# First version of a fused pre-LayerNorm attention and top-2 MoE block in raw Bass, with hand-counted semaphores, a two-slot PSUM ring and overlaid SBUF arenas

A Trainium2 kernel in raw Bass, reviewed for correctness before it was run.

## The reference

~~~python
import numpy as np
import jax
import jax.numpy as jnp
def _softmax(x, axis=-1):
    return jax.nn.softmax(x, axis=axis)
def _gelu(x):
    return jax.nn.gelu(x, approximate=True)
def _silu(x):
    return jax.nn.silu(x)
def _sigmoid(x):
    return jax.nn.sigmoid(x)
def _layernorm(x, axis=-1, eps=1e-05):
    m = jnp.mean(x, axis=axis, keepdims=True)
    v = jnp.var(x, axis=axis, keepdims=True)
    return (x - m) / jnp.sqrt(v + eps)
def _scatter_add(tgt, idx, src, axis=0):
    return tgt.at[idx].add(src)
def _segment_sum(src, seg, n):
    return jax.ops.segment_sum(src, seg, n)
kernel_name = 'mk_seq_preln_d1_jaxref_r4_16c52b'
def setup_inputs(seed: int=0):
    np.random.seed(seed)
    _w = jnp.asarray
    def _L0_attn_setup():
        import jax, jax.numpy as jnp
        import numpy as np
        B, N, D = (2, 512, 256)
        H, DH = (16, 64)
        SOFTCLAMP = 50.0
        SCALE = DH ** (-0.5)
        key = jax.random.key(seed)
        ks = jax.random.split(key, 5)
        std = D ** (-0.5)
        return {'x': jax.random.normal(ks[0], (B, N, D), dtype=jnp.float32), 'Wq': jax.random.normal(ks[1], (H * DH, D), dtype=jnp.float32) * std, 'Wk': jax.random.normal(ks[2], (H * DH, D), dtype=jnp.float32) * std, 'Wv': jax.random.normal(ks[3], (H * DH, D), dtype=jnp.float32) * std, 'Wo': jax.random.normal(ks[4], (D, H * DH), dtype=jnp.float32) * std}
    _L0_attn_in = _L0_attn_setup()
    def _L0_ffn_setup():
        import jax, jax.numpy as jnp
        import numpy as np
        D, FF, E, K = (256, 256, 8, 2)
        B, S = (4, 256)
        def _gelu(x):
            return jax.nn.gelu(x, approximate=False)
        key = jax.random.key(seed)
        ks = jax.random.split(key, 12)
        s = 0.02
        return {'x': jax.random.normal(ks[0], (B, S, D), jnp.float32), 'gate_w': jax.random.normal(ks[1], (D, E), jnp.float32) * s, 'gate_b': jnp.zeros((E,), jnp.float32), 'sw1': jax.random.normal(ks[2], (D, FF), jnp.float32) * s, 'sb1': jnp.zeros((FF,), jnp.float32), 'sw2': jax.random.normal(ks[3], (FF, D), jnp.float32) * s, 'sb2': jnp.zeros((D,), jnp.float32), 'w1': jax.random.normal(ks[4], (E, D, FF), jnp.float32) * s, 'b1': jnp.zeros((E, FF), jnp.float32), 'w2': jax.random.normal(ks[5], (E, FF, D), jnp.float32) * s, 'b2': jnp.zeros((E, D), jnp.float32)}
    _L0_ffn_in = _L0_ffn_setup()
    _d = {'L0_attn_x': _L0_attn_in['x'], 'L0_attn_Wq': _L0_attn_in['Wq'], 'L0_attn_Wk': _L0_attn_in['Wk'], 'L0_attn_Wv': _L0_attn_in['Wv'], 'L0_attn_Wo': _L0_attn_in['Wo'], 'L0_ffn_gate_w': _L0_ffn_in['gate_w'], 'L0_ffn_gate_b': _L0_ffn_in['gate_b'], 'L0_ffn_sw1': _L0_ffn_in['sw1'], 'L0_ffn_sb1': _L0_ffn_in['sb1'], 'L0_ffn_sw2': _L0_ffn_in['sw2'], 'L0_ffn_sb2': _L0_ffn_in['sb2'], 'L0_ffn_w1': _L0_ffn_in['w1'], 'L0_ffn_b1': _L0_ffn_in['b1'], 'L0_ffn_w2': _L0_ffn_in['w2'], 'L0_ffn_b2': _L0_ffn_in['b2']}
    _x0 = _d['L0_attn_x']
    _d['L0_attn_x'] = jax.random.normal(jax.random.fold_in(jax.random.key(seed), 1), (16, 512, 256), dtype=_x0.dtype)
    del _x0
    return _d
def reference(L0_attn_x, L0_attn_Wq, L0_attn_Wk, L0_attn_Wv, L0_attn_Wo, L0_ffn_gate_w, L0_ffn_gate_b, L0_ffn_sw1, L0_ffn_sb1, L0_ffn_sw2, L0_ffn_sb2, L0_ffn_w1, L0_ffn_b1, L0_ffn_w2, L0_ffn_b2):
    def _L0_attn_ref(x, Wq, Wk, Wv, Wo):
        import jax, jax.numpy as jnp
        import numpy as np
        B, N, D = (2, 512, 256)
        H, DH = (16, 64)
        SOFTCLAMP = 50.0
        SCALE = DH ** (-0.5)
        b, n, _ = x.shape
        q = jnp.einsum('bnd,fd->bnf', x, Wq).reshape(b, n, H, DH).transpose(0, 2, 1, 3)
        k = jnp.einsum('bnd,fd->bnf', x, Wk).reshape(b, n, H, DH).transpose(0, 2, 1, 3)
        v = jnp.einsum('bnd,fd->bnf', x, Wv).reshape(b, n, H, DH).transpose(0, 2, 1, 3)
        sim = jnp.einsum('bhid,bhjd->bhij', q, k) * SCALE
        sim = SOFTCLAMP * jnp.tanh(sim / SOFTCLAMP)
        causal = jnp.tril(jnp.ones((n, n), dtype=bool))
        sim = jnp.where(causal, sim, jnp.finfo(sim.dtype).min)
        attn = jax.nn.softmax(sim, axis=-1)
        out = jnp.einsum('bhij,bhjd->bhid', attn, v)
        out = out.transpose(0, 2, 1, 3).reshape(b, n, H * DH)
        return jnp.einsum('bnf,df->bnd', out, Wo)
    def _L0_ffn_ref(x, gate_w, gate_b, sw1, sb1, sw2, sb2, w1, b1, w2, b2):
        import jax, jax.numpy as jnp
        import numpy as np
        D, FF, E, K = (256, 256, 8, 2)
        B, S = (4, 256)
        def _gelu(x):
            return jax.nn.gelu(x, approximate=False)
        Bb, Ss, Dm = x.shape
        t = x.reshape(-1, Dm)
        T = t.shape[0]
        shared = _gelu(t @ sw1 + sb1) @ sw2 + sb2
        probs = jax.nn.softmax(t @ gate_w + gate_b, axis=-1)
        topk_p, topk_i = jax.lax.top_k(probs, K)
        combine = jnp.zeros((T, E), t.dtype).at[jnp.arange(T)[:, None], topk_i].set(topk_p)
        h = _gelu(jnp.einsum('td,edf->etf', t, w1) + b1[:, None, :])
        y = jnp.einsum('etf,efd->etd', h, w2) + b2[:, None, :]
        routed = jnp.einsum('te,etd->td', combine, y)
        return (routed + shared).reshape(Bb, Ss, Dm)
    x = L0_attn_x
    x = x + _L0_attn_ref(_layernorm(x, axis=-1), L0_attn_Wq, L0_attn_Wk, L0_attn_Wv, L0_attn_Wo)
    x = x + _L0_ffn_ref(_layernorm(x, axis=-1), L0_ffn_gate_w, L0_ffn_gate_b, L0_ffn_sw1, L0_ffn_sb1, L0_ffn_sw2, L0_ffn_sb2, L0_ffn_w1, L0_ffn_b1, L0_ffn_w2, L0_ffn_b2)
    return x
_drawn_inputs = setup_inputs
def setup_inputs(seed=0):
    import zlib
    import numpy as np
    out = dict(_drawn_inputs(seed))
    spreads = {'L0_ffn_gate_b': (0.0, 0.521),
     'L0_ffn_sb1': (0.0, 0.536),
     'L0_ffn_sb2': (0.0, 0.1),
     'L0_ffn_b1': (0.0, 0.8),
     'L0_ffn_b2': (0.0, 0.332)}
    factors = {'L0_ffn_w1': 4.301, 'L0_ffn_w2': 4.011}
    for name, (base, spread) in spreads.items():
        noise = np.random.default_rng([zlib.crc32(name.encode()), seed]).standard_normal(out[name].shape)
        drawn = base * np.exp(spread * noise) if base else spread * noise
        out[name] = jnp.asarray(drawn.astype(out[name].dtype))
    for name, factor in factors.items():
        out[name] = (out[name] * factor).astype(out[name].dtype)
    return out
~~~

## The kernel

A first version; none has passed the check yet.

The kernel keeps all weights resident in SBUF as high and low float32r halves and runs 16 sequences through one hardware loop per engine. Scores, QKV projections, transposes, gate logits and expert hidden layers pass through a two-slot PSUM ring that ScalarE or VectorE empties. GpSimd applies the causal mask and sums the keys, and the next sequence's LayerNorm, Q, K and V are prepared during the current one. Scratch buffers of the attention, gate and expert phases share one SBUF arena, and counted semaphores separate the phases.

~~~python
from contextlib import ExitStack
import concourse.bass as bass
from concourse import mybir
F32 = mybir.dt.float32
F32R = mybir.dt.float32r
I32 = mybir.dt.int32
ALU = mybir.AluOpType
ACT = mybir.ActivationFunctionType
AX = mybir.AxisListType
P = 128
D = 256
DC = D // P
NSEQ, N = 16, 512
NT = N // P
H, DH = 16, 64
PAIRS = H // 2
HD = H * DH
HALF = HD // 2
FF = 256
FC = FF // P
E = 8
NE = E + 1
SOFTCLAMP = 50.0
SCALE = DH ** -0.5
EPS = 1e-5
RSQRT_GUESS = float(0x5F3759DF)
NEWTON = 3
LN_STEPS = 4 + 3 * NEWTON
SCORE_UNITS = [[(0, 0)], [(1, 0), (3, N - P)], [(2, 0)]]
UNIT_COLS = [N, N, N // 2]
UNIT_AT = [0, 2 * N, 4 * N]
PROB_COLS = 5 * N
def ring_plan():
    units = []
    for p in range(PAIRS):
        units += [("scores", p, u) for u in range(3)]
        if p + 1 < PAIRS:
            units.append(("qk", p + 1, 0))
        else:
            units.append(("turn1", 0, 0))
        if p == PAIRS // 2:
            units += [("v", 1, 0), ("v", 1, 1)]
    units += [("qk", 0, 0), ("v", 0, 0), ("v", 0, 1), ("turn2", 0, 0), ("gate", 0, 0)]
    units += [("hidden", e, 0) for e in range(NE)]
    return units
RING = ring_plan()
EMPTIED_BY_ACT = ("scores", "v", "hidden")
RING_FIRST = 4
ACT_FIRST = DVE_FIRST = 2
ACT_TURN = sum(k[0] in EMPTIED_BY_ACT for k in RING)
DVE_TURN = len(RING) - ACT_TURN
assert len(RING) % 2 == 0 and RING_FIRST % 2 == 0
def emptied(n):
    by_act = sum(k[0] in EMPTIED_BY_ACT for k in RING[:n + 1])
    return by_act, n + 1 - by_act
def block_program(nc, x, wqT, wkT, wvT, woT, gate_w, gate_b_rows, w1s, w1, w2s, w2,
                  b1_cols, b2_twice, sb2_cols, out):
    with ExitStack() as ctx:
        def sb(name, shape, dt=F32, stack=ctx):
            return stack.enter_context(nc.sbuf_tensor(name, shape, dt))
        def ps(name, shape):
            return ctx.enter_context(nc.psum_tensor(name, shape, F32))
        def sem(name):
            return ctx.enter_context(nc.semaphore(name))
        w_qk = [sb(f"w_qk{s}", [P, 2, DC, HD], F32R) for s in ("h", "l")]
        w_v = [sb(f"w_v{s}", [P, DC, HD], F32R) for s in ("h", "l")]
        w_o = [sb(f"w_o{s}", [P, PAIRS, D], F32R) for s in ("h", "l")]
        w_1 = [sb(f"w_1{s}", [P, NE, DC, FF], F32R) for s in ("h", "l")]
        w_2 = [sb(f"w_2{s}", [P, NE, FC, D], F32R) for s in ("h", "l")]
        w_g = [sb(f"w_g{s}", [P, DC, E], F32R) for s in ("h", "l")]
        b_2 = [sb(f"b_2{s}", [2 * E, D], F32R) for s in ("h", "l")]
        pick = sb("pick", [2 * E, E, P], F32R)
        b1c = sb("b1c", [P, NE, FC])
        sb2c = sb("sb2c", [P, DC])
        gate_b = sb("gate_b", [P, E])
        ident = sb("ident", [P, P])
        ones = sb("ones", [P, DH])
        lower = sb("lower", [P, E, E])
        x_next = sb("x_next", [P, NT, D])
        x_res = sb("x_res", [P, NT, D])
        xnT = [sb(f"xnT{s}", [P, DC, N], F32R) for s in ("h", "l")]
        qkT = [sb(f"qkT{s}", [P, 2, N], F32R) for s in ("h", "l")]
        v = sb("v", [P, NT, HALF])
        stats = sb("stats", [P, NT, 6])
        mean_var = sb("mean_var", [P, NT, 2])
        var_eps = sb("var_eps", [P, NT, 1])
        minus_half = sb("minus_half", [P, NT, 1])
        rstd = sb("rstd", [P, NT, 1])
        newton = sb("newton", [P, NT, 1])
        logit = sb("logit", [P, NT, E])
        row1 = sb("row1", [P, NT, 1])
        prob8 = sb("prob8", [P, NT, E])
        combine = sb("combine", [P, NT, E])
        combine2 = sb("combine2", [P, NT, 2 * E], F32R)
        with ExitStack() as arena:
            prob = [sb(f"prob{k}", [P, PROB_COLS], F32, arena) for k in range(2)]
            key_sum = sb("key_sum", [P, 2, N - P], F32, arena)
            recip = sb("recip", [P, N], F32, arena)
            o_norm = sb("o_norm", [P, N], F32, arena)
            oT = [sb(f"oT{s}", [P, N], F32R, arena) for s in ("h", "l")]
        with ExitStack() as arena:
            attnT = sb("attnT", [P, DC, N], F32, arena)
        with ExitStack() as arena:
            hT = [[sb(f"hT{k}{s}", [P, FC, N], F32R, arena) for s in ("h", "l")] for k in range(2)]
            gelu = sb("gelu", [P, FC, N], F32, arena)
            x2T = [sb(f"x2T{s}", [P, DC, N], F32R, arena) for s in ("h", "l")]
            combineT = sb("combineT", [2 * E, N], F32R, arena)
        with ExitStack() as arena:
            yT = sb("yT", [P, DC, N], F32, arena)
        with ExitStack() as arena:
            stage = [sb(f"stage{k}", [P, 2048], F32, arena) for k in range(3)]
            small = sb("small", [P, DC * E], F32, arena)
            small2 = sb("small2", [2 * E, D], F32, arena)
            pick_f = sb("pick_f", [2 * E, E, P], F32, arena)
        with ExitStack() as arena:
            sb("under_compare", [P, 4 * N], F32, arena)
            greater = sb("greater", [P, NT, E, E], F32, arena)
            equal = sb("equal", [P, NT, E, E], F32, arena)
        ring = [ps(f"ring{k}", [P, 2, N]) for k in range(2)]
        acc = ps("acc", [P, 2, N])
        bank_o = ps("bank_o", [P, N])
        bank_d = ps("bank_d", [P, N])
        small_loaded = sem("small_loaded")
        stage_loaded = [sem(f"stage_loaded{k}") for k in range(3)]
        hi_split = sem("hi_split")
        lo_split = sem("lo_split")
        const_ready = sem("const_ready")
        xnext_loaded = sem("xnext_loaded")
        xres_loaded = sem("xres_loaded")
        stored = sem("stored")
        ring_full = sem("ring_full")
        act_emptied = sem("act_emptied")
        dve_emptied = sem("dve_emptied")
        turn_hi = sem("turn_hi")
        exp_done = sem("exp_done")
        masked = sem("masked")
        sum_steps = sem("sum_steps")
        den_done = sem("den_done")
        o_steps = sem("o_steps")
        attn_done = sem("attn_done")
        attn_copied = sem("attn_copied")
        turned_attn = sem("turned_attn")
        x1_ready = sem("x1_ready")
        ln_steps = sem("ln_steps")
        xn_ready = sem("xn_ready")
        gate_steps = sem("gate_steps")
        gate_exp = sem("gate_exp")
        turned_gate = sem("turned_gate")
        combine_ready = sem("combine_ready")
        spread = sem("spread")
        h_steps = sem("h_steps")
        y_done = sem("y_done")
        acc_done = sem("acc_done")
        y_copied = sem("y_copied")
        turned_y = sem("turned_y")
        out_ready = sem("out_ready")
        pieces = [
            ([(wqT.rearrange("(c p) f -> p c f", p=P), 0, 2048)], [w[:, 0] for w in w_qk], (DC, HD)),
            ([(wkT.rearrange("(c p) f -> p c f", p=P), 0, 2048)], [w[:, 1] for w in w_qk], (DC, HD)),
            ([(wvT.rearrange("(c p) f -> p c f", p=P), 0, 2048)], [w[:, :] for w in w_v], (DC, HD)),
            ([(woT.rearrange("(k p) d -> p k d", p=P), 0, 2048)], [w[:, :] for w in w_o], (PAIRS, D)),
        ]
        for shared, routed, dst in ((w1s, w1, w_1), (w2s, w2, w_2)):
            one = DC * FF
            pieces.append((
                [(shared.rearrange("(c p) f -> p c f", p=P), 0, one),
                 (routed[0:2].rearrange("e (c p) f -> p (e c) f", p=P), one, 3 * one)],
                [w[:, 0:3].rearrange("p e c f -> p (e c) f") for w in dst], (3 * DC, FF)))
            for e0 in (2, 5):
                pieces.append((
                    [(routed[e0:e0 + 3].rearrange("e (c p) f -> p (e c) f", p=P), 0, 3 * one)],
                    [w[:, e0 + 1:e0 + 4].rearrange("p e c f -> p (e c) f") for w in dst], (3 * DC, FF)))
        NPIECES = len(pieces)
        NPARTS = [0, 0, 0]
        piece_loaded = []
        for k, (srcs, _, _) in enumerate(pieces):
            NPARTS[k % 3] += len(srcs)
            piece_loaded.append(16 * NPARTS[k % 3])
        def staged(k):
            (a, b) = pieces[k][2]
            return stage[k % 3][:, 0:a * b].rearrange("p (a b) -> p a b", a=a)
        x_tiles = x.rearrange("s (t p) d -> s p t d", p=P)
        out_tiles = out.rearrange("s (t p) d -> s p t d", p=P)
        block = ctx.enter_context(nc.Block())
        @block.sync
        def _(sp):
            sp.dma_start(x_next[:, :, :], x_tiles[0]).then_inc(xnext_loaded, 16)
            for k, (srcs, _, _) in enumerate(pieces):
                if k == 3:
                    sp.dma_start(small[:, :], gate_w.rearrange("(c p) e -> p c e", p=P)).then_inc(small_loaded, 16)
                    sp.dma_start(small2[:, :], b2_twice).then_inc(small_loaded, 16)
                    sp.dma_start(b1c[:, :, :], b1_cols).then_inc(small_loaded, 16)
                    sp.dma_start(sb2c[:, :], sb2_cols).then_inc(small_loaded, 16)
                    sp.dma_start(gate_b[:, :], gate_b_rows).then_inc(small_loaded, 16)
                if k >= 3:
                    sp.wait_ge(lo_split, k - 2)
                for src, a, b in srcs:
                    dst = stage[k % 3][:, a:b].rearrange("p (a b) -> p a b", b=src.shape[2])
                    sp.dma_start(dst, src).then_inc(stage_loaded[k % 3], 16)
            sp.wait_ge(ring_full, 1)
            with sp.Fori(0, NSEQ) as i:
                sp.dma_start(x_next[:, :, :], x_tiles[(i + 1) % NSEQ]).then_inc(xnext_loaded, 16)
                sp.wait_ge(out_ready, i)
                sp.dma_start(x_res[:, :, :], x_tiles[i]).then_inc(xres_loaded, 16)
                sp.wait_ge(out_ready, i + 1)
                sp.dma_start(out_tiles[i], x_next[:, :, :]).then_inc(stored, 16)
                stores = sp.snap(i * 16 + 16)
                sp.wait_ge(xnext_loaded, 16)
                sp.wait_ge(stored, stores)
        @block.gpsimd
        def _(pool):
            nc.gpsimd.memset(ident[:, :], 0.0)
            nc.gpsimd.memset(ones[:, :], 1.0)
            nc.gpsimd.memset(lower[:, :, :], 1.0)
            nc.gpsimd.memset(pick_f[:, :, :], 0.0).then_inc(const_ready, 1)
            pool.wait_ge(const_ready, 1)
            nc.gpsimd.affine_select(out=ident[:, :], in_=ident[:, :], compare_op=ALU.not_equal, fill=1.0,
                                    base=0, pattern=[[-1, P]], channel_multiplier=1)
            nc.gpsimd.affine_select(out=lower[:, :, :], in_=lower[:, :, :], compare_op=ALU.is_gt, fill=0.0,
                                    base=0, pattern=[[1, E], [-1, E]], channel_multiplier=0)
            nc.gpsimd.affine_select(out=pick_f[:, :, :], in_=pick_f[:, :, :], compare_op=ALU.not_equal,
                                    fill=1.0, base=0, pattern=[[-1, E], [0, P]],
                                    channel_multiplier=1).then_inc(const_ready, 1)
            pool.wait_ge(const_ready, 2)
            nc.gpsimd.affine_select(out=pick_f[:, :, :], in_=pick_f[:, :, :], compare_op=ALU.not_equal,
                                    fill=1.0, base=-E, pattern=[[-1, E], [0, P]],
                                    channel_multiplier=1).then_inc(const_ready, 1)
            with pool.Fori(0, NSEQ) as i:
                for p in range(PAIRS):
                    pb = prob[p % 2]
                    for u in range(3):
                        w = UNIT_COLS[u]
                        tiles = pb[:, UNIT_AT[u]:UNIT_AT[u] + 2 * w].rearrange("p (h q) -> p h q", h=2)
                        exps = pool.snap(i * 24 + (3 * p + u + 1))
                        pool.wait_ge(const_ready, 3)
                        pool.wait_ge(exp_done, exps)
                        for _, at in SCORE_UNITS[u]:
                            diag = tiles[:, :, at:at + P]
                            last = nc.gpsimd.affine_select(out=diag, in_=diag, compare_op=ALU.is_ge, fill=0.0,
                                                           base=0, pattern=[[0, 2], [1, P]],
                                                           channel_multiplier=-1)
                        last.then_inc(masked, 1)
                    t0 = pb[:, 0:2 * N].rearrange("p (h q) -> p h q", h=2)
                    t13 = pb[:, 2 * N:4 * N].rearrange("p (h q) -> p h q", h=2)
                    t2 = pb[:, 4 * N:5 * N].rearrange("p (h q) -> p h q", h=2)
                    pool.wait_ge(masked, i * 24 + 3 * p + 3)
                    pool.wait_ge(den_done, i * 8 + p)
                    nc.gpsimd.tensor_tensor(key_sum[:, :, :], t0[:, :, P:N], t13[:, :, 0:N - P],
                                            ALU.add).then_inc(sum_steps, 1)
                    pool.wait_ge(sum_steps, i * 24 + 3 * p + 1)
                    nc.gpsimd.tensor_tensor(key_sum[:, :, P:], key_sum[:, :, P:], t2[:, :, :],
                                            ALU.add).then_inc(sum_steps, 1)
                    pool.wait_ge(sum_steps, i * 24 + 3 * p + 2)
                    nc.gpsimd.tensor_tensor(key_sum[:, :, 2 * P:], key_sum[:, :, 2 * P:], t13[:, :, N - P:],
                                            ALU.add).then_inc(sum_steps, 1)
        @block.scalar
        def _(act):
            def split_hi(k):
                act.wait_ge(stage_loaded[k % 3], piece_loaded[k])
                nc.scalar.copy(pieces[k][1][0], staged(k)).then_inc(hi_split, 1)
            for k in range(3):
                split_hi(k)
            def copy_v(slot, part, full):
                act.wait_ge(ring_full, full)
                nc.scalar.copy(v[:, 2 * part:2 * part + 2, :], slot[:, :, :]).then_inc(act_emptied, 1)
            for k in range(3, NPIECES):
                split_hi(k)
            for part in range(2):
                copy_v(ring[part], part, 3 + part)
            act.wait_ge(lo_split, NPIECES)
            with act.Fori(0, NSEQ) as i:
                def full(n):
                    return i * len(RING) + (RING_FIRST + n + 1)
                def exponentiate(n):
                    _, p, u = RING[n]
                    cols = prob[p % 2][:, UNIT_AT[u]:UNIT_AT[u] + 2 * UNIT_COLS[u]]
                    act.wait_ge(act_emptied, i * ACT_TURN + (ACT_FIRST + emptied(n)[0]))
                    nc.scalar.activation(cols, cols, ACT.Exp, scale=SOFTCLAMP).then_inc(exp_done, 1)
                waiting = None
                for n, (kind, a, b) in enumerate(RING):
                    slot = ring[n % 2]
                    if kind == "scores":
                        p, u = a, b
                        w = UNIT_COLS[u]
                        if u == 0 and p == 0:
                            act.wait_ge(turned_y, i)
                        if u == 0 and p >= 2:
                            act.wait_ge(den_done, i * 8 + (p - 1))
                        act.wait_ge(ring_full, full(n))
                        dst = prob[p % 2][:, UNIT_AT[u]:UNIT_AT[u] + 2 * w]
                        nc.scalar.activation(dst.rearrange("p (h q) -> p h q", h=2), slot[:, :, 0:w],
                                             ACT.Tanh, scale=SCALE / SOFTCLAMP).then_inc(act_emptied, 1)
                        if waiting is not None:
                            exponentiate(waiting)
                        waiting = n
                    elif waiting is not None and kind in ("v", "turn1"):
                        exponentiate(waiting)
                        waiting = None
                    if kind == "v":
                        copy_v(slot, b, full(n))
                        if a == 0 and b == 1:
                            act.wait_ge(attn_done, i + 1)
                            nc.scalar.copy(attnT[:, 0, :], acc[:, 0, :]).then_inc(attn_copied, 1)
                            act.wait_ge(gate_steps, i * 12 + 3)
                            nc.scalar.activation(logit[:, :, :], logit[:, :, :], ACT.Exp).then_inc(gate_exp, 1)
                    if kind == "hidden":
                        e = a
                        act.wait_ge(ring_full, full(n))
                        if e >= 1:
                            act.wait_ge(h_steps, i * 26 + (3 * e - 1))
                        for c in range(FC):
                            last = nc.scalar.activation(gelu[:, c, :], slot[:, c, :], ACT.Gelu,
                                                        bias=b1c[:, e, c:c + 1])
                        last.then_inc(act_emptied, 1)
                act.wait_ge(acc_done, i * 2 + 1)
                nc.scalar.activation(yT[:, 0, :], acc[:, 0, :], ACT.Identity,
                                     bias=sb2c[:, 0:1]).then_inc(y_copied, 1)
        @block.vector
        def _(dve):
            def split_lo(k):
                dve.wait_ge(hi_split, k + 1)
                nc.vector.tensor_tensor(pieces[k][1][1], staged(k), pieces[k][1][0].bitcast(F32),
                                        ALU.subtract).then_inc(lo_split, 1)
            def layernorm_stats(src, steps):
                for t in range(NT):
                    last = nc.vector.bn_stats(stats[:, t, :], src[:, t, :])
                last.then_inc(ln_steps, 1)
                stats_done = dve.snap(steps + 1)
                dve.wait_ge(xnext_loaded, 16)
                dve.wait_ge(ln_steps, stats_done)
                for t in range(NT):
                    last = nc.vector.bn_aggr(mean_var[:, t, :], stats[:, t, :])
                last.then_inc(ln_steps, 1)
                dve.wait_ge(ln_steps, steps + 2)
                nc.vector.tensor_scalar(var_eps[:, :, :], mean_var[:, :, 1:2], EPS, None, ALU.add)
                nc.vector.tensor_scalar(minus_half[:, :, :], mean_var[:, :, 1:2], EPS, -0.5, ALU.add,
                                        ALU.mult).then_inc(ln_steps, 1)
                dve.wait_ge(ln_steps, steps + 3)
                nc.vector.tensor_scalar(rstd[:, :, :].bitcast(I32), var_eps[:, :, :].bitcast(I32), -0.5,
                                        RSQRT_GUESS, ALU.mult, ALU.add).then_inc(ln_steps, 1)
                for k in range(NEWTON):
                    dve.wait_ge(ln_steps, steps + (4 + 3 * k))
                    nc.vector.tensor_tensor(newton[:, :, :], rstd[:, :, :], rstd[:, :, :],
                                            ALU.mult).then_inc(ln_steps, 1)
                    dve.wait_ge(ln_steps, steps + (5 + 3 * k))
                    nc.vector.tensor_tensor(newton[:, :, :], newton[:, :, :], minus_half[:, :, :],
                                            ALU.mult).then_inc(ln_steps, 1)
                    dve.wait_ge(ln_steps, steps + (6 + 3 * k))
                    nc.vector.scalar_tensor_tensor(rstd[:, :, :], newton[:, :, :], 1.5, rstd[:, :, :],
                                                   ALU.add, ALU.mult).then_inc(ln_steps, 1)
            def layernorm_apply(src, steps):
                dve.wait_ge(ln_steps, steps + LN_STEPS)
                for t in range(NT):
                    last = nc.vector.tensor_scalar(x_next[:, t, :], src[:, t, :], mean_var[:, t, 0:1],
                                                   rstd[:, t, :], ALU.subtract, ALU.mult)
                last.then_inc(xn_ready, 1)
            def empty_split(dst, slot, full, his):
                dve.wait_ge(ring_full, full)
                nc.vector.tensor_copy(dst[0][:, :, :], slot[:, :, :]).then_inc(turn_hi, 1)
                dve.wait_ge(turn_hi, his)
                nc.vector.tensor_tensor(dst[1][:, :, :], slot[:, :, :], dst[0][:, :, :].bitcast(F32),
                                        ALU.subtract).then_inc(dve_emptied, 1)
            dve.wait_ge(xnext_loaded, 16)
            layernorm_stats(x_next, 0)
            layernorm_apply(x_next, 0)
            for k in range(2):
                split_lo(k)
            dve.wait_ge(const_ready, 3)
            nc.vector.tensor_copy(pick[:, :, :], pick_f[:, :, :])
            empty_split(xnT, ring[0], 1, 1)
            split_lo(2)
            empty_split(qkT, ring[1], 2, 2)
            dve.wait_ge(small_loaded, 16 * 5)
            g3 = small[:, :].rearrange("p (c e) -> p c e", c=DC)
            nc.vector.tensor_copy(w_g[0][:, :, :], g3)
            nc.vector.tensor_copy(b_2[0][:, :], small2[:, :]).then_inc(gate_steps, 1)
            dve.wait_ge(gate_steps, 1)
            nc.vector.tensor_tensor(w_g[1][:, :, :], g3, w_g[0][:, :, :].bitcast(F32), ALU.subtract)
            nc.vector.tensor_tensor(b_2[1][:, :], small2[:, :], b_2[0][:, :].bitcast(F32),
                                    ALU.subtract).then_inc(gate_steps, 1)
            dve.wait_ge(gate_steps, 2)
            for k in range(3, NPIECES):
                split_lo(k)
            with dve.Fori(0, NSEQ) as i:
                def full(n):
                    return i * len(RING) + (RING_FIRST + n + 1)
                def his(n):
                    return i * (DVE_TURN - 1) + (DVE_FIRST + emptied(n)[1])
                def normalise(p):
                    dve.wait_ge(den_done, i * 8 + (p + 1))
                    nc.vector.reciprocal(recip[:, :], bank_d[:, :]).then_inc(o_steps, 1)
                    dve.wait_ge(o_steps, i * 32 + (4 * p + 1))
                    nc.vector.tensor_tensor(o_norm[:, :], bank_o[:, :], recip[:, :], ALU.mult).then_inc(o_steps, 1)
                    dve.wait_ge(o_steps, i * 32 + (4 * p + 2))
                    nc.vector.tensor_copy(oT[0][:, :], o_norm[:, :]).then_inc(o_steps, 1)
                    dve.wait_ge(o_steps, i * 32 + (4 * p + 3))
                    nc.vector.tensor_tensor(oT[1][:, :], o_norm[:, :], oT[0][:, :].bitcast(F32),
                                            ALU.subtract).then_inc(o_steps, 1)
                for p in range(PAIRS):
                    if p == 6:
                        layernorm_apply(x_next, i * (2 * LN_STEPS) + LN_STEPS)
                    if p + 1 < PAIRS:
                        n = RING.index(("qk", p + 1, 0))
                        empty_split(qkT, ring[n % 2], full(n), his(n))
                    else:
                        n = RING.index(("turn1", 0, 0))
                        empty_split(xnT, ring[n % 2], full(n), his(n))
                    if p >= 1:
                        normalise(p - 1)
                    if p == 5:
                        dve.wait_ge(xnext_loaded, i * 16 + 32)
                        layernorm_stats(x_next, i * (2 * LN_STEPS) + LN_STEPS)
                n = RING.index(("qk", 0, 0))
                empty_split(qkT, ring[n % 2], full(n), his(n))
                normalise(PAIRS - 1)
                dve.wait_ge(attn_done, i + 1)
                nc.vector.tensor_copy(attnT[:, 1, :], acc[:, 1, :]).then_inc(attn_copied, 1)
                dve.wait_ge(turned_attn, i + 1)
                dve.wait_ge(xres_loaded, i * 16 + 16)
                for k, bank in enumerate((bank_o, bank_d)):
                    half = x_res[:, 2 * k:2 * k + 2, :].rearrange("p t d -> p (t d)")
                    last = nc.vector.tensor_tensor(half, half, bank[:, :], ALU.add)
                last.then_inc(x1_ready, 1)
                dve.wait_ge(x1_ready, i + 1)
                layernorm_stats(x_res, i * (2 * LN_STEPS) + 2 * LN_STEPS)
                layernorm_apply(x_res, i * (2 * LN_STEPS) + 2 * LN_STEPS)
                n = RING.index(("turn2", 0, 0))
                empty_split(x2T, ring[n % 2], full(n), his(n))
                n = RING.index(("gate", 0, 0))
                gates = ring[n % 2][:, 0, 0:NT * E].rearrange("p (t e) -> p t e", t=NT)
                step = [0]
                def then(ins):
                    step[0] += 1
                    ins.then_inc(gate_steps, 1)
                    dve.wait_ge(gate_steps, i * 12 + (2 + step[0]))
                dve.wait_ge(ring_full, full(n))
                nc.vector.tensor_tensor(logit[:, :, :], gates, gate_b[:, None, :].to_broadcast([P, NT, E]),
                                        ALU.add).then_inc(dve_emptied, 1)
                dve.wait_ge(dve_emptied, i * DVE_TURN + (DVE_FIRST + emptied(n)[1]))
                then(nc.vector.tensor_reduce(row1[:, :, :], logit[:, :, :], AX.X, ALU.max))
                then(nc.vector.tensor_tensor(logit[:, :, :], logit[:, :, :],
                                             row1[:, :, :].to_broadcast([P, NT, E]), ALU.subtract))
                dve.wait_ge(gate_exp, i + 1)
                then(nc.vector.tensor_reduce(row1[:, :, :], logit[:, :, :], AX.X, ALU.add))
                then(nc.vector.reciprocal(row1[:, :, :], row1[:, :, :]))
                then(nc.vector.tensor_tensor(prob8[:, :, :], logit[:, :, :],
                                             row1[:, :, :].to_broadcast([P, NT, E]), ALU.mult))
                shape = [P, NT, E, E]
                other = prob8[:, :, None, :].to_broadcast(shape)
                own = prob8[:, :, :, None].to_broadcast(shape)
                nc.vector.tensor_tensor(greater[:, :, :, :], other, own, ALU.is_gt)
                then(nc.vector.tensor_tensor(equal[:, :, :, :], other, own, ALU.is_equal))
                then(nc.vector.tensor_tensor(equal[:, :, :, :], equal[:, :, :, :],
                                             lower[:, None, :, :].to_broadcast(shape), ALU.mult))
                then(nc.vector.tensor_tensor(greater[:, :, :, :], greater[:, :, :, :], equal[:, :, :, :],
                                             ALU.add))
                then(nc.vector.tensor_reduce(combine[:, :, :], greater[:, :, :, :], AX.X, ALU.add))
                then(nc.vector.scalar_tensor_tensor(combine[:, :, :], combine[:, :, :], 2.0, prob8[:, :, :],
                                                    ALU.is_lt, ALU.mult))
                then(nc.vector.tensor_copy(combine2[:, :, 0:E], combine[:, :, :]))
                then(nc.vector.tensor_tensor(combine2[:, :, E:], combine[:, :, :],
                                             combine2[:, :, 0:E].bitcast(F32), ALU.subtract))
                assert step[0] == 12
                dve.wait_ge(turned_gate, i + 1)
                nc.vector.tensor_copy(combineT[:, :], bank_d[0:2 * E, :]).then_inc(combine_ready, 1)
                for e in range(NE):
                    n = RING.index(("hidden", e, 0))
                    dve.wait_ge(act_emptied, i * ACT_TURN + (ACT_FIRST + emptied(n)[0]))
                    if e >= 1:
                        bank = bank_o if e % 2 else bank_d
                        dve.wait_ge(spread, i * 8 + e)
                        nc.vector.tensor_tensor(gelu[:, :, :], gelu[:, :, :],
                                                bank[:, None, :].to_broadcast([P, FC, N]),
                                                ALU.mult).then_inc(h_steps, 1)
                        dve.wait_ge(h_steps, i * 26 + 3 * e)
                    if e >= 2:
                        dve.wait_ge(y_done, i * 9 + (e - 1))
                    hh, hl = hT[e % 2]
                    nc.vector.tensor_copy(hh[:, :, :], gelu[:, :, :]).then_inc(h_steps, 1)
                    dve.wait_ge(h_steps, i * 26 + (3 * e + 1))
                    nc.vector.tensor_tensor(hl[:, :, :], gelu[:, :, :], hh[:, :, :].bitcast(F32),
                                            ALU.subtract).then_inc(h_steps, 1)
                dve.wait_ge(acc_done, i * 2 + 2)
                nc.vector.tensor_scalar(yT[:, 1, :], acc[:, 1, :], sb2c[:, 1:2], None,
                                        ALU.add).then_inc(y_copied, 1)
                dve.wait_ge(turned_y, i + 1)
                for k, bank in enumerate((bank_o, bank_d)):
                    half = slice(2 * k, 2 * k + 2)
                    last = nc.vector.tensor_tensor(x_next[:, half, :].rearrange("p t d -> p (t d)"),
                                                   x_res[:, half, :].rearrange("p t d -> p (t d)"),
                                                   bank[:, :], ALU.add)
                last.then_inc(out_ready, 1)
        @block.tensor
        def _(pe):
            def product(dst, w, m, start, stop):
                pe.matmul(dst, w[0], m[0], start=start, stop=False)
                pe.matmul(dst, w[0], m[1], start=False, stop=False)
                return pe.matmul(dst, w[1], m[0], start=False, stop=stop)
            def turn_tokens(slot, src):
                for c in range(DC):
                    for t in range(NT):
                        last = pe.transpose(slot[:, c, t * P:(t + 1) * P], src[:, t, c * P:(c + 1) * P],
                                            ident[:, :])
                last.then_inc(ring_full, 1)
            def project_qk(slot, p):
                for m in range(2):
                    for c in range(DC):
                        last = product(slot[:, m, :], [w[:, m, c, p * P:(p + 1) * P] for w in w_qk],
                                       [a[:, c, :] for a in xnT], c == 0, c == DC - 1)
                last.then_inc(ring_full, 1)
            def project_v(slot, half, part):
                for k in range(2):
                    t = 2 * part + k
                    for c in range(DC):
                        last = product(slot[:, k, :], [a[:, c, t * P:(t + 1) * P] for a in xnT],
                                       [w[:, c, half * HALF:(half + 1) * HALF] for w in w_v],
                                       c == 0, c == DC - 1)
                last.then_inc(ring_full, 1)
            pe.wait_ge(const_ready, 3)
            pe.wait_ge(xn_ready, 1)
            turn_tokens(ring[0], x_next)
            pe.wait_ge(lo_split, 2)
            pe.wait_ge(dve_emptied, 1)
            project_qk(ring[1], 0)
            pe.wait_ge(lo_split, 3)
            project_v(ring[0], 0, 0)
            pe.wait_ge(dve_emptied, 2)
            project_v(ring[1], 0, 1)
            pe.wait_ge(lo_split, NPIECES)
            pe.wait_ge(gate_steps, 2)
            with pe.Fori(0, NSEQ) as i:
                def acts(k):
                    return i * ACT_TURN + (ACT_FIRST + k)
                def dves(k):
                    return i * DVE_TURN + (DVE_FIRST + k)
                turn = [0]
                def slot_for(*unit):
                    n = turn[0]
                    assert RING[n] == unit
                    turn[0] += 1
                    if n < 2:
                        pe.wait_ge(act_emptied, acts(0))
                    elif RING[n - 2][0] in EMPTIED_BY_ACT:
                        pe.wait_ge(act_emptied, acts(emptied(n - 2)[0]))
                    else:
                        pe.wait_ge(dve_emptied, dves(emptied(n - 2)[1]))
                    return ring[n % 2]
                def scores(p, u):
                    slot = slot_for("scores", p, u)
                    if u == 0:
                        n = RING.index(("qk", p, 0)) if p else -1
                        pe.wait_ge(dve_emptied, dves(emptied(n)[1] if p else 0))
                    for j, at in SCORE_UNITS[u]:
                        q = slice(j * P, N)
                        for n, (a, b) in enumerate(((0, 0), (0, 1), (1, 0))):
                            for h in range(2):
                                r = slice(h * DH, (h + 1) * DH)
                                last = pe.matmul(slot[:, h, at:at + N - j * P],
                                                 qkT[a][r, 1, j * P:(j + 1) * P], qkT[b][r, 0, q],
                                                 start=(n == 0), stop=(n == 2))
                    last.then_inc(ring_full, 1)
                def values(p):
                    if p == 0:
                        pe.wait_ge(out_ready, i)
                        pe.wait_ge(act_emptied, acts(0))
                    else:
                        pe.wait_ge(o_steps, i * 32 + (4 * p - 2))
                    if p == PAIRS // 2:
                        n = RING.index(("v", 1, 1))
                        pe.wait_ge(act_emptied, acts(emptied(n)[0]))
                    units = [(u, j, at) for u in range(3) for j, at in SCORE_UNITS[u]]
                    for k, (u, j, at) in enumerate(units):
                        pe.wait_ge(masked, i * 24 + (3 * p + u + 1))
                        for h in range(2):
                            f = (p % (PAIRS // 2)) * P + h * DH
                            a = UNIT_AT[u] + h * UNIT_COLS[u] + at
                            pe.matmul(bank_o[h * DH:(h + 1) * DH, j * P:N], v[:, j, f:f + DH],
                                      prob[p % 2][:, a:a + N - j * P],
                                      start=(k == 0), stop=(k == len(units) - 1))
                def denominators(p):
                    pe.wait_ge(sum_steps, i * 24 + (3 * p + 3))
                    for h in range(2):
                        pe.matmul(bank_d[h * DH:(h + 1) * DH, 0:P], ones[:, :],
                                  prob[p % 2][:, h * N:h * N + P], start=True, stop=True)
                    for h in range(2):
                        last = pe.matmul(bank_d[h * DH:(h + 1) * DH, P:N], ones[:, :], key_sum[:, h, :],
                                         start=True, stop=True)
                    last.then_inc(den_done, 1)
                def project_out(p):
                    pe.wait_ge(o_steps, i * 32 + (4 * p + 4))
                    for c in range(DC):
                        last = product(acc[:, c, :], [w[:, p, c * P:(c + 1) * P] for w in w_o],
                                       [a[:, :] for a in oT], p == 0, p == PAIRS - 1)
                    if p == PAIRS - 1:
                        last.then_inc(attn_done, 1)
                def turn_back(src, done):
                    for t in range(NT):
                        bank = (bank_o, bank_d)[t // 2]
                        for c in range(DC):
                            at = (t % 2) * D + c * P
                            last = pe.transpose(bank[:, at:at + P], src[:, c, t * P:(t + 1) * P], ident[:, :])
                    last.then_inc(done, 1)
                for p in range(PAIRS):
                    scores(p, 0)
                    scores(p, 1)
                    if p >= 2:
                        project_out(p - 2)
                    scores(p, 2)
                    if p + 1 < PAIRS:
                        project_qk(slot_for("qk", p + 1, 0), p + 1)
                    else:
                        slot = slot_for("turn1", 0, 0)
                        pe.wait_ge(xn_ready, i * 2 + 2)
                        turn_tokens(slot, x_next)
                    if p >= 1:
                        values(p - 1)
                    if p == PAIRS // 2:
                        for part in range(2):
                            project_v(slot_for("v", 1, part), 1, part)
                    if p >= 1:
                        denominators(p - 1)
                last_pair = PAIRS - 1
                project_out(last_pair - 1)
                slot = slot_for("qk", 0, 0)
                n = RING.index(("turn1", 0, 0))
                pe.wait_ge(dve_emptied, dves(emptied(n)[1]))
                project_qk(slot, 0)
                values(last_pair)
                project_v(slot_for("v", 0, 0), 0, 0)
                denominators(last_pair)
                project_v(slot_for("v", 0, 1), 0, 1)
                project_out(last_pair)
                pe.wait_ge(attn_copied, i * 2 + 2)
                turn_back(attnT, turned_attn)
                slot = slot_for("turn2", 0, 0)
                pe.wait_ge(xn_ready, i * 2 + 3)
                turn_tokens(slot, x_next)
                slot = slot_for("gate", 0, 0)
                n = RING.index(("turn2", 0, 0))
                pe.wait_ge(dve_emptied, dves(emptied(n)[1]))
                for t in range(NT):
                    for c in range(DC):
                        last = product(slot[:, 0, t * E:(t + 1) * E], [a[:, c, t * P:(t + 1) * P] for a in x2T],
                                       [w[:, c, :] for w in w_g], c == 0, c == DC - 1)
                last.then_inc(ring_full, 1)
                def hidden(e):
                    slot = slot_for("hidden", e, 0)
                    for f in range(FC):
                        for c in range(DC):
                            last = product(slot[:, f, :], [w[:, e, c, f * P:(f + 1) * P] for w in w_1],
                                           [a[:, c, :] for a in x2T], c == 0, c == DC - 1)
                    last.then_inc(ring_full, 1)
                def spread_weight(e):
                    bank = bank_o if e % 2 else bank_d
                    if e >= 3:
                        pe.wait_ge(h_steps, i * 26 + 3 * (e - 2))
                    pe.matmul(bank[:, :], pick[:, e - 1, :], combineT[:, :], start=True,
                              stop=True).then_inc(spread, 1)
                def expert_out(e):
                    pe.wait_ge(h_steps, i * 26 + (3 * e + 2))
                    for c in range(DC):
                        for f in range(FC):
                            last = product(acc[:, c, :], [w[:, e, f, c * P:(c + 1) * P] for w in w_2],
                                           [a[:, f, :] for a in hT[e % 2]], e == 0 and f == 0,
                                           e == NE - 1 and f == FC - 1)
                        if e == NE - 1:
                            last.then_inc(acc_done, 1)
                    if e < NE - 1:
                        last.then_inc(y_done, 1)
                hidden(0)
                hidden(1)
                pe.wait_ge(gate_steps, i * 12 + (2 + 12))
                for t in range(NT):
                    last = pe.transpose(bank_d[0:2 * E, t * P:(t + 1) * P], combine2[:, t, :].bitcast(F32),
                                        ident[:, :])
                last.then_inc(turned_gate, 1)
                expert_out(0)
                pe.wait_ge(combine_ready, i + 1)
                spread_weight(1)
                for c in range(DC):
                    for w in b_2:
                        pe.matmul(acc[:, c, :], w[:, c * P:(c + 1) * P], combineT[:, :], start=False,
                                  stop=False)
                for e in range(1, NE):
                    if e + 1 < NE:
                        hidden(e + 1)
                        spread_weight(e + 1)
                    expert_out(e)
                pe.wait_ge(y_copied, i * 2 + 2)
                turn_back(yT, turned_y)
                assert turn[0] == len(RING)
_OUT = "out_dram"
def kernel(L0_attn_x, L0_attn_Wq, L0_attn_Wk, L0_attn_Wv, L0_attn_Wo, L0_ffn_gate_w, L0_ffn_gate_b,
           L0_ffn_sw1, L0_ffn_sb1, L0_ffn_sw2, L0_ffn_sb2, L0_ffn_w1, L0_ffn_b1, L0_ffn_w2, L0_ffn_b2):
    import numpy as np
    import concourse.bacc as bacc
    from concourse.bass_utils import run_bass_kernel_spmd
    def laid(a):
        return np.ascontiguousarray(a)
    b1 = np.concatenate([np.asarray(L0_ffn_sb1)[None], np.asarray(L0_ffn_b1)])
    arrays = {
        "x": laid(L0_attn_x),
        "wqT": laid(np.asarray(L0_attn_Wq).T),
        "wkT": laid(np.asarray(L0_attn_Wk).T),
        "wvT": laid(np.asarray(L0_attn_Wv).T),
        "woT": laid(np.asarray(L0_attn_Wo).T),
        "gate_w": laid(L0_ffn_gate_w),
        "gate_b_rows": laid(np.broadcast_to(np.asarray(L0_ffn_gate_b), (P, E))),
        "w1s": laid(L0_ffn_sw1),
        "w1": laid(L0_ffn_w1),
        "w2s": laid(L0_ffn_sw2),
        "w2": laid(L0_ffn_w2),
        "b1_cols": laid(b1.reshape(NE, FC, P).transpose(2, 0, 1)),
        "b2_twice": laid(np.concatenate([np.asarray(L0_ffn_b2)] * 2)),
        "sb2_cols": laid(np.asarray(L0_ffn_sb2).reshape(DC, P).T),
    }
    nc = bacc.Bacc("TRN2", target_bir_lowering=False, num_devices=1)
    args = [nc.dram_tensor(f"in_{k}", a.shape, mybir.dt.from_np(a.dtype), kind="ExternalInput").ap()
            for k, a in arrays.items()]
    out = nc.dram_tensor(_OUT, (NSEQ, N, D), F32, kind="ExternalOutput").ap()
    block_program(nc, *args, out)
    r = run_bass_kernel_spmd(nc, [{f"in_{k}": a for k, a in arrays.items()}], core_ids=[0])
    return r.results[0][_OUT]
~~~

## The check

The check is the build for the chip, then a run in the instruction-level simulator with its race detector on. The run must end, and the outputs must be finite and agree with the reference within bounds. The ways it can end:

A. it passes
B. a data race: two accesses to the same memory (SBUF, PSUM or DRAM) that nothing orders, a PSUM bank conflict among them
C. a semaphore race: a wait that different increments can meet, or an increment or clear that is not ordered with a wait and can change what the wait sees
D. deadlock or hang: instructions wait on each other for ever, whether the build finds the cycle, the simulator stops, or the run times out
E. NaN or inf turns up in an output or on the way
F. wrong values: finite, but they differ from the reference by more than the check allows
G. a read of memory that was never written or still holds another tile's data, or an access out of bounds
H. the build refuses the kernel: no space, an operand or instruction that the hardware rules do not allow, or a check of the builder such as low-precision accumulation
I. the chip stops the program with an error

## The review, before the run

**Space.** Resident SBUF tensors come to about 180,300 bytes per partition. The largest arena (attention) adds 31,744, giving about 212,160 with padding. The Trainium skill's SBUF page leaves about 208 KiB (212,992), so it fits narrowly. PSUM is 4 + 2 + 1 + 1 = 8 banks.

**Ring.** `RING` has 48 units, 37 emptied by ScalarE and 11 by VectorE. The prologue gives 4 full, 2 and 2, matching `RING_FIRST`, `ACT_FIRST` and `DVE_FIRST`. `turn_hi` grows by 10 per trip, which is `DVE_TURN - 1`. Safe.

**Other counts.**
- `ln_steps` is 13 per LayerNorm, 26 per trip.
- `o_steps` is 32, `h_steps` is 2 + 8·3 = 26, and `sum_steps`, `masked` and `exp_done` are 24 each.
- `stage_loaded` thresholds count both DMAs of pieces 4 and 7.
- No wait cycle was found. The delayed `exponentiate(waiting)` always runs before PE needs that unit's mask.

**Buffers closed.**
- `qkT`, `xnT` and `v` are overwritten only after a `ring_full` that follows their last PE reader.
- `oT` for pair p is written after a ring unit that follows `project_out(p-1)`.
- `prob` reuse waits on `den_done`, and `key_sum` likewise.
- `x_next` passes through load, normalise, transpose and store, with `stored` waited before the reload.
- `bank_o` and `bank_d` are guarded by `o_steps`, `out_ready`, `gate_steps`, `combine_ready` and `h_steps`.

**PSUM groups.** Score unit 1 puts two complete groups in one bank, one after the other. The later `start` clears only bits, as the Trainium skill's PSUM page says. Heads 0 and 1 use different banks for scores and different quadrants for values. Safe.

**Gate softmax: the least trusted place.** The prologue raises `gate_steps` to 2. In the loop `then` adds one per step:
- the `ALU.max` reduce brings it to `i*12 + 3`;
- the in-place `logit - row1` subtract brings it to `i*12 + 4`.

ScalarE runs `act.wait_ge(gate_steps, i * 12 + 3)` and then the in-place `ACT.Exp` on `logit`. That wait is met when the max is done, before the subtract. VectorE passes its own wait for the same value and issues the subtract. Both engines then read and write all of `logit` with nothing between them. VectorE's `gate_exp` wait comes only after the subtract and does not hold ScalarE back. ScalarE has nothing else to do there, so the overlap is real from trip 0. The threshold needed is `i*12 + 4`.

**Second unordered pair: `yT` over `hT`.** Both arenas start at the same base, so `yT[:, 0, :]` occupies bytes 0–2047, the same as `hT[0][0][:, 0, :]`. The last expert is e = 8, and 8 % 2 = 0 selects `hT[0]`. `expert_out(8)` increments `acc_done` after c = 0, while the c = 1 products still read `hT[0]`. ScalarE waits only for `acc_done, i * 2 + 1` before writing `yT[:, 0, :]`. VectorE's half waits for `i * 2 + 2` and is safe.

**Other overlays.** `attnT` over `prob0`, `x2T` over `key_sum` and `oT`, and `greater`/`equal` over `prob0` are covered by `attn_done`. The next trip's `prob` waits on `turned_y`.

**Numerics.** The hi/lo split with three products keeps near-fp32 accuracy. Scores are soft-clamped at 50, so exp without a max stays finite. The rank test with `lower` matches `top_k` tie order. Gelu is the exact form the reference asks for. Denominators cover every allowed key.

**Build doubts.** `small[:, :]` is [128, 16] while its DMA source is [128, 2, 8]; the element counts agree. `x_tiles[(i + 1) % NSEQ]` needs a modulo on a loop register. The float32r score matmuls use K = 64 at partition 64. None is plainly illegal.

Chances: A 3%, B 85%, C 2%, D 2%, E 1%, F 2%, G 1%, H 4%, I 0%.
Forecast: B

## The result

The version failed with a data race.

~~~text
RaceCondition: Single-core race (core 0)
READ(logit) without proper synchronization with prior op WRITE(logit) which is DVE instruction #149, but this READ is only synchronized with DVE instructions through #148.
Prior Instruction I-1149 : DVE TensorTensor wait:S[gate_steps]>=R[DVE_tmp_1146] out=[dt.float32@logit_set:[[32, 128], [1, 32]]] in=[dt.float32@logit_set:[[32, 128], [1, 32]], dt.float32@row1_set:[[4, 128], [1, 4], [0, 8]]] op=AluOpType.subtract  update:S[gate_steps]++1
Current Instruction I-609 : ACT Activation wait:S[gate_steps]>=R[Activation_tmp_606] out=[dt.float32@logit_set:[[32, 128], [1, 32]]] in=[dt.float32@logit_set:[[32, 128], [1, 32]], 0, 1, 0] func=ActivationFunctionType.Exp  update:S[gate_exp]++1
~~~

## The repair

A later version passed the same check. Against the failing version:

~~~diff
--- before.py
+++ after.py
@@ -106,6 +106,7 @@
             x2T = [sb(f"x2T{s}", [P, DC, N], F32R, arena) for s in ("h", "l")]
             combineT = sb("combineT", [2 * E, N], F32R, arena)
         with ExitStack() as arena:
+            sb("under_yT", [P, 4 * N], F32, arena)
             yT = sb("yT", [P, DC, N], F32, arena)
         with ExitStack() as arena:
             stage = [sb(f"stage{k}", [P, 2048], F32, arena) for k in range(3)]
@@ -200,11 +201,12 @@
             sp.wait_ge(ring_full, 1)
             with sp.Fori(0, NSEQ) as i:
                 sp.dma_start(x_next[:, :, :], x_tiles[(i + 1) % NSEQ]).then_inc(xnext_loaded, 16)
+                sp.wait_ge(xnext_loaded, 16)
                 sp.wait_ge(out_ready, i)
                 sp.dma_start(x_res[:, :, :], x_tiles[i]).then_inc(xres_loaded, 16)
                 sp.wait_ge(out_ready, i + 1)
                 sp.dma_start(out_tiles[i], x_next[:, :, :]).then_inc(stored, 16)
-                stores = sp.snap(i * 16 + 16)
+                stores = sp.to_reg(i * 16 + 16)
                 sp.wait_ge(xnext_loaded, 16)
                 sp.wait_ge(stored, stores)
         @block.gpsimd
@@ -231,7 +233,7 @@
                     for u in range(3):
                         w = UNIT_COLS[u]
                         tiles = pb[:, UNIT_AT[u]:UNIT_AT[u] + 2 * w].rearrange("p (h q) -> p h q", h=2)
-                        exps = pool.snap(i * 24 + (3 * p + u + 1))
+                        exps = pool.to_reg(i * 24 + (3 * p + u + 1))
                         pool.wait_ge(const_ready, 3)
                         pool.wait_ge(exp_done, exps)
                         for _, at in SCORE_UNITS[u]:
@@ -301,7 +303,7 @@
                         if a == 0 and b == 1:
                             act.wait_ge(attn_done, i + 1)
                             nc.scalar.copy(attnT[:, 0, :], acc[:, 0, :]).then_inc(attn_copied, 1)
-                            act.wait_ge(gate_steps, i * 12 + 3)
+                            act.wait_ge(gate_steps, i * 12 + 4)
                             nc.scalar.activation(logit[:, :, :], logit[:, :, :], ACT.Exp).then_inc(gate_exp, 1)
                     if kind == "hidden":
                         e = a
@@ -325,7 +327,7 @@
                 for t in range(NT):
                     last = nc.vector.bn_stats(stats[:, t, :], src[:, t, :])
                 last.then_inc(ln_steps, 1)
-                stats_done = dve.snap(steps + 1)
+                stats_done = dve.to_reg(steps + 1)
                 dve.wait_ge(xnext_loaded, 16)
                 dve.wait_ge(ln_steps, stats_done)
                 for t in range(NT):
@@ -474,7 +476,7 @@
                                                 ALU.mult).then_inc(h_steps, 1)
                         dve.wait_ge(h_steps, i * 26 + 3 * e)
                     if e >= 2:
-                        dve.wait_ge(y_done, i * 9 + (e - 1))
+                        dve.wait_ge(y_done, i * 8 + (e - 1))
                     hh, hl = hT[e % 2]
                     nc.vector.tensor_copy(hh[:, :, :], gelu[:, :, :]).then_inc(h_steps, 1)
                     dve.wait_ge(h_steps, i * 26 + (3 * e + 1))
~~~

## Which parts matter

Each of these was run through the same check:

- the repair without its part at lines 203 to 203 (from `sp.wait_ge(out_ready, i)`) of the failing version: passed the check
- the repair without its part at lines 207 to 207 (from `stores = sp.snap(i * 16 + 16)`) of the failing version: passed the check
- the repair without its part at lines 234 to 234 (from `exps = pool.snap(i * 24 + (3 * p + u + 1))`) of the failing version: passed the check
- only the part of the repair at lines 304 to 304 (from `act.wait_ge(gate_steps, i * 12 + 3)`) of the failing version: failed with a data race ("RaceCondition: Single-core race (core 0) / WRITE(yT) without proper synchronization with prior op READ(hT0h) which is PE instruction #801, but this WRITE is only synchronized with PE instructions through #798. / Prior Instruction I-2506 :  PE Matmult out=[dt.float32@acc_set+512:[[1024, 128], [1, 512]]] in=[dt.float32r@hT0h_set:[[1024, 128], [1, 512]], dt.float32r@w_2l_set+4224:[[4608, 128], [1, 128]]] start_tensor_calc=False stop_tensor_calc=False tile_size=(128, 128) tile_position=(0, 0) ")
- the repair without its part at lines 109 to 109 (from `yT = sb("yT", [P, DC, N], F32, arena)`) of the failing version: failed with a data race ("RaceCondition: Single-core race (core 0) / WRITE(yT) without proper synchronization with prior op READ(hT0h) which is PE instruction #801, but this WRITE is only synchronized with PE instructions through #798. / Prior Instruction I-2493 :  PE Matmult out=[dt.float32@acc_set+512:[[1024, 128], [1, 512]]] in=[dt.float32r@hT0h_set:[[1024, 128], [1, 512]], dt.float32r@w_2l_set+4224:[[4608, 128], [1, 128]]] start_tensor_calc=False stop_tensor_calc=False tile_size=(128, 128) tile_position=(0, 0) ")
- the repair without its part at lines 328 to 477 (from `stats_done = dve.snap(steps + 1)`) of the failing version: deadlocked ("DeadlockException: Deadlock detected! / simulate(): machine quiescent with 33 timeline(s) still parked — deadlock: /   core 0 I-100: parked on SemWait { wait: SyncWait { sync_type: semaphore, id: 135, ant_name: Some("out_ready"), wait_mode: sem_ge_reg, wait_value: None, wait_reg: Some("SP_tmp_83") }, receive_overhead_ns: 0 }")

## Why

**The reported fault.** `gate_steps` is 2 when the loop starts, and each `then` adds one. The max reduction therefore brings it to `i * 12 + 3`, and the in-place subtract of `row1` from `logit` brings it to `i * 12 + 4`.

ScalarE runs `act.wait_ge(gate_steps, i * 12 + 3)` and then `ACT.Exp` in place on `logit`. That wait opens when the max is done. VectorE's own wait inside `then` opens at the same count, and it issues the subtract. VectorE's `gate_exp` wait comes after the subtract, so it does not keep the subtract from overlapping Exp. The message says this: the prior write is DVE #149, `op=AluOpType.subtract`, while the read is ordered only through #148.

Raising the threshold to `i * 12 + 4` makes Exp wait for the subtract's completion. That is a cure, not a silencing: it waits on the instruction that produces the data. With that part alone, the report moves on to `yT`.

**A second race, hidden behind the first.** `yT` and `hT[0][0]` started at the same arena base. `expert_out(8)` uses `hT[8 % 2] = hT[0]`, and `acc_done` rises after c = 0. ScalarE then writes `yT[:, 0, :]` while c = 1 still reads `hT[0]`.

The message fits. The offset `w_2l_set+4224` is 8·512 + 0·256 + 1·128, so e = 8, f = 0, c = 1. #799, #800 and #801 are the three matmuls of that `product`, and #798 is the last one of c = 0.

`under_yT` is 4·512·4 = 8192 bytes, exactly the two halves of `hT[0]`. So `yT` now lies on `hT[1]`, last read by `expert_out(7)`, which finishes before `acc_done` can rise. That also cures the cause. Left out of the repair, the `yT` race returns.

**A third fault, a deadlock.** `y_done` rises only for e < 8, so 8 times per trip, but VectorE waits for `i * 9 + (e - 1)`.

- Trip 1, e = 2 needs 10. Trip 0 gave 8, and `expert_out(0)` and `expert_out(1)` make 10. It passes, one expert later than needed.
- Trip 2, e = 2 needs 19. Two trips gave 16, and `expert_out(0)` and `expert_out(1)` make 18.

In VectorE's code the `y_done` wait stands before the copy to `hh` and the subtract to `hl` of e = 2, which raise `h_steps` to 52 + 8 = 60. In PE's code, `expert_out(2)` first waits for `h_steps` 60, and its end would raise `y_done` to 19. So VectorE waits for PE's `expert_out(2)`, and PE waits for VectorE work that comes after that wait. `i * 8` removes the cycle.

Without the part at lines 328 to 477, the run deadlocked. The printed line shows only SP parked on `out_ready`, which fits, since SP needs VectorE's end-of-trip result.

**Lines with nothing to do with it.** The added `sp.wait_ge(xnext_loaded, 16)` is already met on entering the loop, because `ring_full` ≥ 1 follows VectorE's wait for that load. The check passes without it. The `to_reg` changes at lines 207 and 234, each left out alone, are likewise not needed.

**Not settled.** The `stats_done` change was removed only together with the `y_done` change, so no run separates them. The arithmetic makes `y_done` sufficient for the deadlock. The `stats_done` change alone is not run. No run removes only the `gate_steps` part from the full repair.

## On a chip

The Trainium skill's page "Trainium Architecture — The Big Picture" says engines run in parallel and that unsynchronised access to the same memory is a real hazard, so Exp could read `logit` before or during the subtract, or have its result overwritten, and the gate weights could be wrong without an error. The `y_done` cycle is a matter of counts in the code, so it would hang on a chip as well. No chip run is shown.

## The review in hindsight

The forecast was right and named the reported pair. The deciding step was to number the `then` steps: "the `ALU.max` reduce brings it to `i*12 + 3`", the subtract to `i*12 + 4`, set against ScalarE's threshold. It then noted that `gate_exp` does not hold ScalarE back. It also found the `yT` over `hT[0]` race with the same c = 0 / c = 1 reasoning that the later message confirms.

There is one real flaw. The review wrote "No wait cycle was found", with 2% on deadlock, but its list of counts leaves out `y_done`. It checked `h_steps`, `o_steps`, `sum_steps` and others per trip, and never set the increments of `y_done` against its stride. `if e < NE - 1:` gives 8 increments per trip, while the wait says `i * 9`. Running the wait with i = 2, e = 2 (19 needed, 18 available) shows the hang before any run. Trip 0 is unaffected and trip 1 still passes, so a check of the first two trips alone does not show it. The race came first in the run, so the letter did not depend on this.

## What to carry to other kernels

For every counted semaphore, compare the stride in `i * stride + offset` with the increments actually made in one trip, and evaluate the waits for at least the third trip: an excess of one can pass trip 1 and lock in trip 2. When a consumer waits on a chain of steps, check that the threshold belongs to the last step that writes its data. For overlaid arenas, check who last reads the bytes under each buffer, and whether the semaphore the writer waits on comes after that read.
